# A change to a kernel

A Trainium2 kernel in Tile. Each change is traced through the code before it is run; then its result is given, and at the end why.

## The inputs

The reference program's inputs, by name, type and shape:

~~~text
x: float32 [16, 256, 256]
ctx_1024: float32 [16, 120, 256]
g_xattn: float32 [1]
g_ffn: float32 [1]
L0_xattn_pe: float32 [512, 64]
L0_xattn_W_in: float32 [256, 256]
L0_xattn_b_in: float32 [256]
L0_xattn_g_ln: float32 [256]
L0_xattn_beta_ln: float32 [256]
L0_xattn_Wp1: float32 [64, 320]
L0_xattn_bp1: float32 [320]
L0_xattn_Wp2: float32 [320, 256]
L0_xattn_bp2: float32 [256]
L0_xattn_a: float32 [1]
L0_xattn_g1: float32 [256]
L0_xattn_be1: float32 [256]
L0_xattn_W1a: float32 [256, 512]
L0_xattn_b1a: float32 [512]
L0_xattn_W1b: float32 [512, 256]
L0_xattn_b1b: float32 [256]
L0_xattn_g2: float32 [256]
L0_xattn_be2: float32 [256]
L0_xattn_W2a: float32 [256, 512]
L0_xattn_b2a: float32 [512]
L0_xattn_W2b: float32 [512, 256]
L0_xattn_b2b: float32 [256]
L0_ffn_Wm: float32 [256, 256]
L0_ffn_bm: float32 [256]
L0_ffn_expert_emb: float32 [32, 16]
L0_ffn_W1: float32 [16, 32, 128]
L0_ffn_b1: float32 [16, 128]
L0_ffn_W2: float32 [16, 128, 32]
L0_ffn_b2: float32 [16, 32]
L0_ffn_Wo: float32 [256, 256]
L0_ffn_bo: float32 [256]
~~~

## The kernel

This version passes the check below. Parts that the changes do not touch are left out, as marked.

~~~python
from contextlib import ExitStack
from functools import partial
from itertools import chain
import concourse.bass as bass
import concourse.tile as tile
from concourse import mybir
from concourse.masks import make_identity
from concourse._compat import with_exitstack
FP = mybir.dt.float32
FR = mybir.dt.float32r
I32 = mybir.dt.int32
AF = mybir.ActivationFunctionType
ALU = mybir.AluOpType
AX = mybir.AxisListType
PSUM = bass.MemoryType.PSUM
DRAM = bass.MemoryType.DRAM
P = 128
B, L, D = 16, 256, 256
S = 120
SH = S // 2
SQ = SH // 2
LF = 512
DPOS = 64
DP1 = DPOS + D
DFF = 2 * D
NM = DFF // P
H, HD, E, I = 8, 32, 16, 128
NT = B * L // P
NB = 8
TB = 512
EPS = 1e-5
PW = 320
CH = 8
NK = P // CH
KST = 3 * HD + 2
GE = 2
AHEAD = 2
COPIES = 4
LOG2E = 1.4426950408889634
MAGIC = 1.5 * 2**23 + 127
EXP2 = (-0.00132646, 0.00967162, -0.05550735, 0.2402224, -0.69314698)
GUESS = 0.703952253
CUBIC = 0.375 ** 0.5
NH = 3
WIN = L + SQ
N1 = 4
XB = 5
FINISH = 8 * 3 * D
ROUTE = 12 * TB + 6 * TB
MLP = 24 * TB + 12 * NM * D
IDLE = 2 * TB
PARTS = 1, 1, 1
HALVES = ("turn", "first", "turn", "first"), ("conv", "second", "conv", "second")
PREPARE = 20
LAG = 2
LOAD = E + 2
LASTS = 20, 20
SWITCH = 16, 16
COLS, at = {}, 0
# ... lines 60 to 65 left out
NCOL = at
ROWS_Z = {n: i * D for i, n in enumerate(("b_in", "g_ln", "beta_ln"))}
ROWS = {n: i * D for i, n in enumerate(("b1b", "b2b", "bo"))}
NROW = 3 * D
# ... lines 70 to 73 left out
):
    nc = tc.nc
    dram = ctx.enter_context(tc.tile_pool(name="dram", bufs=1, space=DRAM))
    base = ctx.enter_context(tc.tile_pool(name="base", bufs=1))
    const = ctx.enter_context(tc.tile_pool(name="const", bufs=1))
    small = ctx.enter_context(tc.tile_pool(name="small", bufs=2))
    x_tiles = x.rearrange("(t p) d -> p t d", p=P)
    out_tiles = out.rearrange("(t p) d -> p t d", p=P)
    cv = const.tile([P, NCOL], FP, name="cv")
    ident = const.tile([P, P], FP, name="ident")
    rev = const.tile([P, E], FP, name="rev")
    Y = const.tile([P, NT, D], FP, name="Y")
    mv1 = const.tile([P, NT, 2], FP, name="mv1")
    mv2 = const.tile([P, NT, 2], FP, name="mv2")
    mv3 = const.tile([P, NT, 2], FP, name="mv3")
    def col(name, i=0, n=P):
        c = COLS[name] + i
        return cv[0:n, c : c + 1]
    def scalar(name, func):
        t = const.tile([P, 1], FP, name=f"s_{name}")
        nc.scalar.activation(t, col(name), func)
        return t
    def split(hi, lo, src, scale, eng=None):
        eng = eng or nc.vector
        eng.tensor_scalar(hi, src, scale, None, ALU.mult)
        nc.vector.scalar_tensor_tensor(lo, src, scale, hi.bitcast(FP), ALU.mult, ALU.subtract)
    def rsqrt_eps(*args, **kwargs):
        gen = rsqrt_some(*args, **kwargs)
        try:
            while True:
                next(gen)
        except StopIteration as e:
            return e.value
    def rsqrt_some(name, v, n, parts=P, twice=False, pool=small, bufs=2):
        m = 2 * n if twice else n
        ve, r, t = (
            pool.tile([P, m], FP, name=f"{name}_{k}", tag=f"{name}_{k}", bufs=bufs)[0:parts]
# ... lines 111 to 131 left out
    def stats(mv, i, src, parts=P):
        st = small.tile([P, 6], FP, name="bn", tag="bn", bufs=4)[0:parts]
        nc.vector.bn_stats(st, src)
        nc.vector.bn_aggr(mv[0:parts, i, :], st)
    def offset(mean, r, n):
        off = small.tile([P, n], FP, name="off", tag=f"off{n}", bufs=4 if n == 4 else 2)
        nc.vector.scalar_tensor_tensor(off, mean, -1.0, r, ALU.mult, ALU.mult)
        return off
    def normed(dst, src, mv, t0, r, off=None):
        mean = mv[:, t0 : t0 + 4, 0]
        for j in range(4):
            c = slice(j, j + 1)
            if off is not None:
                nc.scalar.activation(
                    dst[:, j, :], src[:, j, :], AF.Identity, bias=off[:, c], scale=r[:, c]
                )
            else:
                nc.vector.tensor_scalar(
                    dst[:, j, :], src[:, j, :], mean[:, c], r[:, c], ALU.subtract, ALU.mult
                )
    def parted(dst, src, row, n):
        for j in range(0, 4, 4 // n):
            k = slice(j, j + 4 // n)
            nc.gpsimd.tensor_tensor(
                dst[:, k, :], src[:, k, :], row.unsqueeze(1).to_broadcast([P, 4 // n, D]), ALU.add
            )
    def three(out, pairs):
        n = len(pairs)
        for i, ((l_hi, l_lo), (r_hi, r_lo)) in enumerate(pairs):
            for j, (l, r) in enumerate(((l_hi, r_hi), (l_hi, r_lo), (l_lo, r_hi))):
                nc.tensor.matmul(
                    out=out, lhsT=l, rhs=r, start=(i == 0 and j == 0),
                    stop=(i == n - 1 and j == 2),
                )
    def shift_through(ps, w, be, b, dst):
        for m in range(NM):
            for k in range(2):
                nc.tensor.matmul(
                    out=ps[:, m : m + 1], lhsT=w[:, k, bass.ts(m, P)], rhs=col(be, k),
                    start=(k == 0), stop=(k == 1),
                )
            yield
        c = COLS[b]
        nc.vector.tensor_tensor(dst, ps[:, 0:NM], cv[:, c : c + NM], ALU.add)
    def pair(pool, name, shape, bufs=1):
        return tuple(
            pool.tile(shape, FR, name=f"{name}_{k}", tag=f"{name}_{k}", bufs=bufs)
            for k in ("hi", "lo")
        )
    def turn(job, bank, place=None):
        job.nt = place or pair(base, "nt", [P, 2, TB])
        for k in range(2):
            ps = bank("turn")
            for j in range(4):
                nc.tensor.transpose(ps[:, bass.ts(j, P)], job.n[:, j, bass.ts(k, P)], ident)
            hi, lo = (t[:, k] for t in job.nt)
            nc.scalar.copy(hi, ps)
            nc.vector.tensor_tensor(lo, ps, hi.bitcast(FP), ALU.subtract)
            yield 4 * P
    def project(ps, job, w, m):
        hi, lo = job.nt
        c = bass.ts(m, P)
        three(ps, [((w[0][:, k, c], w[1][:, k, c]), (hi[:, k], lo[:, k])) for k in range(2)])
    def first(job, bank, w, b, bh, by_table):
        job.s = []
        for m in range(NM):
            ps = bank("first")
            project(ps, job, w, m)
            if job.room:
                hi, lo, f = job.room(m)
            else:
                hi, lo = pair(s_in[0], "s", [P, TB], s_in[1])
                f = base.tile([P, TB], FP, name="silu", tag="silu", bufs=2)
            job.s.append((hi, lo))
            if by_table:
                nc.scalar.activation(hi, ps, AF.Silu, bias=b[:, m : m + 1])
                nc.scalar.activation(f, ps, AF.Silu, bias=b[:, m : m + 1])
            else:
                nc.scalar.activation(f, ps, AF.Tanh, bias=bh[:, m : m + 1], scale=0.5)
                nc.vector.tensor_scalar(f, f, 0.5, 0.5, ALU.mult, ALU.add)
                nc.vector.scalar_tensor_tensor(f, ps, b[:, m : m + 1], f, ALU.add, ALU.mult)
                nc.vector.tensor_copy(hi, f)
            eng = nc.vector if by_table and (m >= NM // 2 or job.by_vector) else nc.gpsimd
            eng.tensor_tensor(lo, f, hi.bitcast(FP), ALU.subtract)
            yield 6 * TB
    def second(job, bank, v, done, wide, bias=None):
        s = job.s
        def part(ps, j2, j, k, halves, whole):
            c = bass.ts(2 * j2 + j, P)
            for i, (l, r) in halves:
                nc.tensor.matmul(
                    out=ps[:, j, :], lhsT=s[k][l][:, c], rhs=v[r][:, k],
                    start=(k == 0 and i == 0 and not (whole and (j or bias))),
                    stop=(k == NM - 1 and i == 2 and not (whole and not j)),
                )
        halves = tuple(enumerate(((0, 0), (0, 1), (1, 0))))
        def two():
            return bank("second").rearrange("p (j d) -> p j d", j=2)
        if wide:
            both = [two(), two()]
            if bias:
                for ps in both:
                    nc.tensor.matmul(
                        out=ps, lhsT=bias[0], rhs=bias[1].unsqueeze(1).to_broadcast([2 * HD, 2, D]),
                        start=True, stop=False,
                    )
            for k in range(NM):
                for h in (halves[:2], halves[2:]):
                    for j in range(4):
                        part(both[j // 2], j // 2, j % 2, k, h, True)
                if k < NM - 1:
                    yield
            for j2 in range(2):
                done(j2, both[j2])
            yield
            return
        for j2 in range(2):
            ps = two()
            for j in range(2):
                for k in range(NM):
                    part(ps, j2, j, k, halves, False)
                if j == 0:
                    yield 3 * NM * D
            done(j2, ps)
            yield 3 * NM * D
    class Mlp2:
        def __init__(self, i, room=None):
            self.i, self.room, self.by_vector = i, room, False
        def stats(self):
            for t in range(4 * self.i, 4 * self.i + 4):
                stats(mv2, t, Y[:, t, :])
        def norms(self, *more):
            t0, jobs = 4 * self.i, (self, *more)
            n = 4 * len(jobs)
            r = rsqrt_eps(f"r2{n}", mv2[:, t0 : t0 + n, 1], n)
            for k, job in enumerate(jobs):
                job.r = r[:, 4 * k : 4 * k + 4]
        def load(self):
            t0 = 4 * self.i
            self.x = base.tile([P, 4, D], FP, name="xr", tag="xr")
            nc.sync.dma_start(self.x, x_tiles[:, t0 : t0 + 4, :])
        def prep(self, pool=base, name="n"):
            t0 = 4 * self.i
            self.n = pool.tile([P, 4, D], FP, name=name, tag=name)
            off = offset(mv2[:, t0 : t0 + 4, 0], self.r, 4) if self.i else None
            normed(self.n, Y[:, t0 : t0 + 4, :], mv2, t0, self.r, off)
        def stream(self):
            t0 = 4 * self.i
            nc.vector.scalar_tensor_tensor(
                self.x, Y[:, t0 : t0 + 4, :], tgx, self.x, ALU.mult, ALU.add
            )
            parted(self.x, self.x, tb2b, PARTS[0])
        def first(self, bank):
            return first(self, bank, w2, b2f, b2h, self.i < 2)
        def second(self, bank):
            t0 = 4 * self.i
            def done(j2, ps):
                y = Y[:, t0 + 2 * j2 : t0 + 2 * j2 + 2, :]
                nc.vector.scalar_tensor_tensor(
                    y, ps, tgx, self.x[:, 2 * j2 : 2 * j2 + 2, :], ALU.mult, ALU.add
                )
                for j in (t0 + 2 * j2, t0 + 2 * j2 + 1):
                    stats(mv3, j, Y[:, j, :])
            return second(self, bank, v2, done, self.i < 2)
# ... lines 296 to 310 left out
    NG = 4 * H
    grp = [P, NG, E]
    g_d = {}
    class Route:
        def __init__(self, i):
            self.i = i
        def norms(self):
            t0 = 4 * self.i
            self.r = rsqrt_eps("r3", mv3[:, t0 : t0 + 4, 1], 4)
        def prep(self):
            t0 = 4 * self.i
            y = Y[:, t0 : t0 + 4, :]
            self.n = base.tile([P, 4, D], FP, name="n", tag="n")
            off = offset(mv3[:, t0 : t0 + 4, 0], self.r, 4) if self.i else None
            normed(self.n, y, mv3, t0, self.r, off)
        def shift(self):
            y = Y[:, 4 * self.i : 4 * self.i + 4, :]
            parted(y, y, tbo, PARTS[2])
        def first(self, bank):
            self.t = pair(route, "t", [P, 2, TB])
            self.td = dram.tile([2, 2, P, TB], FP, name="t_d", tag="t_d", bufs=2)
            for q in range(2):
                hi, lo = (t[:, q] for t in self.t)
                ps = bank("first")
                project(ps, self, wm, q)
                nc.scalar.activation(hi, ps, AF.Identity, bias=col("bm", q))
                nc.vector.scalar_tensor_tensor(
                    lo, ps, col("bm", q), hi.bitcast(FP), ALU.add, ALU.subtract
                )
                for k, t in enumerate((hi, lo)):
                    nc.sync.dma_start(self.td[q, k], t.bitcast(FP))
                yield 6 * TB
        def second(self, bank):
            ps = bank("second")
            pairs = [((bd[0][:, q], bd[1][:, q]), tuple(t[:, q] for t in self.t)) for q in range(2)]
            three(ps, pairs)
            yield from self.choose(ps)
        def choose(self, ps):
            lg = route.tile([P, TB], FP, name="gt", tag="gt")
            nc.vector.transpose(lg, ps)
            lg = lg.rearrange("p (g e) -> p g e", e=E)
            def t3(name):
                return route.tile(grp, FP, name=name, tag=name)
            def t2(name):
                return small.tile([P, NG], FP, name=name, tag=name, bufs=1)
            def wide(t):
                return t.unsqueeze(2).to_broadcast(grp)
# ... lines 358 to 394 left out
            gt = route.tile([P, TB], FP, name="gt", tag="gt")
            nc.vector.transpose(gt, self.ex.rearrange("p g e -> p (g e)"))
            yield
            gd = dram.tile([H, COPIES, E, TB], FP, name="g_d", tag="g_d", bufs=2)
            for k in range(COPIES):
                nc.sync.dma_start(gd[:, k], gt)
            g_d[self.i] = gd
    def some(gen, n=1):
        for _ in range(n):
            next(gen, None)
    def fetch_gates(n, t):
        per = 2 * E // GE
        i, q, e = n // per, n % per // (E // GE), n % (E // GE) * GE
        src = bass.AP(
            tensor=g_d[i].tensor, offset=g_d[i].offset + (4 * q * COPIES * E + e) * TB,
            ap=[[E * TB, 4 * COPIES], [0, HD // COPIES], [1, GE * TB]],
        )
        nc.sync.dma_start(t.rearrange("p e t -> p (e t)"), src)
    def load_stacks(i, td):
        for q in range(2):
            t = stacks[(2 * i + q) % 3]
            for part, k in enumerate((0, 1, 0)):
                nc.sync.dma_start(
                    t[bass.ts(part, HD)].bitcast(FP), td[q, k].rearrange("(h r) t -> r h t", r=HD)
                )
    def lay_some(job, j):
        v = job.lay.rearrange("p j d -> p (j d)").rearrange("p (b j t) -> p b j t", j=4, t=HD)
        for k in range(j, j + 2):
            nc.vector.transpose(v[:, :, k, :], job.n[:, k, :])
    def lay_down(job):
        job.laid = dram.tile([2 * P, TB], FP, name="laid_d", tag="laid_d", bufs=4)
        for a in range(4):
            nc.sync.dma_start(
                job.laid.rearrange("(b i) (a c) -> a i b c", i=HD, a=4)[a],
                job.lay[bass.ts(a, HD)]
                .rearrange("p j d -> p (j d)")
                .rearrange("p (b c) -> p b c", c=P),
            )
    def fetch(job):
        t = base.tile([P, 4, D], FP, name="n", tag="n")
        job.turned = t.rearrange("p j d -> p (j d)").rearrange("p (k c) -> p k c", k=2)
        nc.sync.dma_start(job.turned, job.laid.rearrange("(k f) c -> f k c", k=2))
    with ExitStack() as ph:
        banks = {
            name: ph.enter_context(tc.tile_pool(name=f"b_{name}", bufs=2, space=PSUM))
            for name in ("turn", "first", "second", "conv")
        }
        def bank(name):
            return banks[name].tile([P, TB], FP, name=f"b_{name}", tag=f"b_{name}")
        first_p = ph.enter_context(tc.tile_pool(name="first_p", bufs=1, side="right"))
        early = ph.enter_context(tc.tile_pool(name="early", bufs=2, side="right"))
        s_in = early, NM + 2
        cst = ph.enter_context(ExitStack())
        conv_p = cst.enter_context(tc.tile_pool(name="conv_p", bufs=1, side="right"))
        front_st = ph.enter_context(ExitStack())
        front = front_st.enter_context(tc.tile_pool(name="front", bufs=1))
        zn = conv_p.tile([P, P // 2, 2, 3 * B], FP, name="zn")
        w1 = tuple(first_p.tile([P, 2, DFF], FR, name=f"w1_{k}", bufs=1) for k in ("hi", "lo"))
        v1 = tuple(first_p.tile([P, NM, D], FR, name=f"v1_{k}", bufs=1) for k in ("hi", "lo"))
        filt_d = dram.tile([D, 2 * PW], FP, name="filt_d")
        xs, hankel = {}, {}
        bc = front.tile([P, NROW], FP, name="bc", bufs=1)
        def row(name):
            return bc[:, ROWS[name] : ROWS[name] + D]
        def load_x(i):
            if i in (2, 3):
                xs[i] = conv_p.tile([P, 4, D], FP, name="xt", tag="xt", bufs=2)
            else:
                xs[i] = early.tile([P, 4, D], FP, name="xb", tag="xb", bufs=XB - 2)
            queue = nc.gpsimd if i > 1 else nc.sync
            queue.dma_start(xs[i], x_tiles[:, 4 * i : 4 * i + 4, :])
        def hank_tile():
            return conv_p.tile([P, CH * WIN], FP, name="hk", tag="hk", bufs=NH)
# ... lines 468 to 480 left out
        def staged(src, k, n, queue):
            t = first_p.tile([P, 4 * D], FP, name="stage", tag="stage", bufs=2)
            t = t.rearrange("p (k n) -> p k n", n=n)[:, 0:k]
            queue.dma_start(t, src)
            return t
# ... lines 486 to 496 left out
        w_in = front.tile([P, 2, D], FP, name="w_in")
# ... lines 498 to 505 left out
        def load_ctx(g, queue=nc.scalar):
            queue.dma_start(ctx_sb[g], ctx_r[:, :, bass.ts(g, 4 * P)])
        load_ctx(0)
        b_in = front.tile([P, D], FP, name="b_in")
        nc.scalar.dma_start(b_in, rows_z[0:D].partition_broadcast(P))
        gz = front.tile([P, 2, P], FP, name="gz")
# ... lines 512 to 532 left out
        ones = front.tile([P, 8 * TB // P], FR, name="ones")
        nc.gpsimd.memset(ones.bitcast(FP), 1.0)
        nc.scalar.copy(ones, ones.bitcast(FP))
        unit = dram.tile([P, 8 * TB // P], FP, name="unit")
        pick = early.tile([2 * HD, P], FR, name="pick", bufs=1)
# ... lines 538 to 541 left out
        low = slice(HD, 2 * HD)
        def two_parts(t, src):
            nc.vector.tensor_copy(t, src[0 : 2 * HD])
            nc.vector.tensor_tensor(t[low], src[low], t[low].bitcast(FP), ALU.subtract)
        pick_z = front.tile([P, P], FR, name="pick_z")
# ... lines 547 to 552 left out
        both = front.tile([P, P], FP, name="both")
# ... lines 554 to 559 left out
        for w in (w_in[:, 0], w_in[:, 1], b_in):
            mean = front.tile([P, 1], FP, name="w_mean", tag="w_mean", bufs=3)
# ... lines 562 to 564 left out
        bz = front.tile([P, P], FR, name="bz")
# ... lines 566 to 571 left out
        b1_in = early.tile([2 * HD, D], FR, name="b1_in", bufs=1)
        two_parts(b1_in, row("b1b"))
        nc.gpsimd.memset(zn[:, :, :, B : 2 * B], 0.0)
        filt = front.tile([P, 2, 2, PW], FP, name="filt")
        nc.gpsimd.memset(filt, 0.0)
        ea = scalar("a", AF.Exp)
        nea = const.tile([P, 1], FP, name="nea")
# ... lines 579 to 609 left out
        ss = front.tile([P, 32], FP, name="ss")
        class Context:
            def __init__(self, half):
                self.half = half
            def product(self):
                self.ss = ss[:, bass.ts(self.half, 16)]
                for t in range(4):
# ... lines 617 to 631 left out
                    sq = front.tile([P, 4, P], FP, name="sq", tag="sq")
# ... lines 633 to 641 left out
        def context_root(half):
            c = bass.ts(half, 16)
            var = bank("turn")[:, 0:16]
            nc.tensor.matmul(out=var, lhsT=both, rhs=ss[:, c], start=True, stop=True)
            return rsqrt_eps("rz", var, 16, pool=front)
# ... lines 647 to 666 left out
        def roots(first, last):
            for _ in some_roots(first, last):
                pass
        def some_roots(first, last):
            n, t = 4 * (last - first), slice(4 * first, 4 * last)
            r = yield from rsqrt_some(f"r1{first}", mv1[:, t, 1], n, twice=True, pool=early, bufs=1)
            both = [(r[:, k : k + n], offset(mv1[:, t, 0], r[:, k : k + n], n)) for k in (n, 0)]
            for i in range(first, last):
                c = bass.ts(i - first, 4)
                root[i] = [(r[:, c], off[:, c]) for r, off in both]
        def early_roots(first, last):
            for i in range(first, last):
                waits = 6 if i >= XB else 0
                while i not in xs:
                    yield
                for _ in range(waits):
                    yield
                for j in range(4):
                    stats(mv1, 4 * i + j, xs[i][:, j, :])
                    if j % 2:
                        yield
            yield from some_roots(first, last)
            yield
        class Mlp1:
            room, by_vector = None, False
            def __init__(self, i):
                self.i = i
            def norms(self):
                i = self.i
                self.x = xb = xs[i]
                if i < 2:
                    for j in range(4):
                        stats(mv1, 4 * i + j, xb[:, j, :])
                    roots(i, i + 1)
            def prep(self):
                self.prep_n()
                self.prep_x()
            def prep_n(self):
                i, xb = self.i, self.x
                r, off = root[i][0]
                self.n = early.tile([P, 4, D], FP, name="n1", tag="n1")
                normed(self.n, xb, mv1, 4 * i, r, off if i > N1 else None)
            def prep_x(self):
                r, off = root[self.i][1]
                normed(self.x, self.x, mv1, 4 * self.i, r, off)
            def first(self, bank):
                return first(self, bank, w1, b1f, None, True)
            def second(self, bank):
                def done(j2, ps):
                    nonlocal done_b
                    xb = self.x[:, 2 * j2 : 2 * j2 + 2, :]
                    t = 4 * self.i + 2 * j2
                    y = Y[:, t : t + 2, :]
                    d = done_k * CH
                    def part(t, c):
                        return t.rearrange("p j (g d) -> p j g d", g=2)[:, :, :, c]
                    was, to_be = slice(0, d), slice(d, P)
                    if d:
                        x_c, y_c = part(xb, was), part(y, was)
                        nc.vector.tensor_tensor(x_c, part(ps, was), x_c, ALU.add)
                        nc.gpsimd.tensor_tensor(y_c, x_c, y_c, ALU.mult)
                    if d < P:
                        nc.vector.tensor_tensor(
                            part(y, to_be), part(ps, to_be), part(xb, to_be), ALU.add
                        )
                    done_b += 1
                return second(self, bank, v1, done, True, (pick, b1_in))
        y4 = Y.rearrange("p (b h) (g d) -> p h b g d", h=2, g=2)
        turned = {}
        def conv_mm(n):
            hk = hankel.pop(n)
            outs = [bank("conv") for g in range(2)]
            t = conv_p.tile([P, 2, L], FP, name="cvs", tag="cvs", bufs=2)
            for i in range(4):
                e, k = i // 2, i % 2
                for g, ps in enumerate(outs):
                    rows = slice(g * hw, g * hw + SH)
                    for c in range(4):
                        nc.tensor.matmul(
# ... lines 746 to 749 left out
                        )
            for g, ps in enumerate(outs):
                nc.scalar.copy(t[:, g], ps[:, 0:L])
            turned[n] = t
            if n + NH < NK:
                load_hankel(n + NH)
        def conv_turn(n):
            nonlocal done_k
            t = turned.pop(n)
            ps = bank("turn")
            for h in range(2):
                for g in range(2):
# ... lines 762 to 773 left out
        def conv():
            for k in range(NK):
                conv_mm(k)
                if k:
                    conv_turn(k - 1)
                yield
            conv_turn(NK - 1)
            yield
        b1f, b2f, b2h = (const.tile([P, NM], FP, name=n) for n in ("b1f", "b2f", "b2h"))
        def gained(t, g, w):
            for k in range(2):
                split(w[0][:, k], w[1][:, k], t[:, k], col(g, k))
        m0 = Mlp1(0)
        Context(0).product()
        for _ in context_norm(0, context_root(0), range(2, 16, 3)):
# ... lines 789 to 794 left out
        gained(w1a, "g1", w1)
        nc.scalar.copy(v1[0], w1b)
        nc.gpsimd.tensor_tensor(v1[1], w1b, v1[0].bitcast(FP), ALU.subtract)
        jobs = [m0] + [Mlp1(i) for i in range(1, NB)]
        jobs[1].norms()
        jobs[1].prep()
        for _ in shift_through(bank("first"), w1a, "be1", "b1a", b1f):
            pass
        for _ in turn(m0, bank):
            pass
        m0.by_vector = True
        rest = context_norm(1, rz, range(2))
        some(rest, 7)
        for m, _ in enumerate(m0.first(bank)):
            some(rest, 5)
        for i in range(2, XB):
            load_x(i)
        t_w2 = staged(W2a.rearrange("(c p) n -> p c n", p=P), 2, DFF, nc.gpsimd)
        t_v2 = staged(W2b.rearrange("(c p) n -> p c n", p=P), NM, D, nc.gpsimd)
        tb2b = const.tile([P, D], FP, name="tb2b")
        nc.vector.tensor_scalar(tb2b, row("b2b"), tgx, None, ALU.mult)
        tbo = const.tile([P, D], FP, name="tbo")
        nc.vector.tensor_scalar(tbo, row("bo"), tgf, None, ALU.mult)
        front_st.close()
        late = ctx.enter_context(tc.tile_pool(name="late", bufs=1))
        w2 = pair(late, "w2", [P, 2, DFF])
        v2 = pair(late, "v2", [P, NM, D])
        def halves(parts, src):
            nc.scalar.copy(parts[0], src)
            nc.gpsimd.tensor_tensor(parts[1], src, parts[0].bitcast(FP), ALU.subtract)
        def early_weights():
            yield from shift_through(bank("first"), t_w2, "be2", "b2a", b2f)
            nc.vector.tensor_scalar(b2h, b2f, 0.5, None, ALU.mult)
            yield
            gained(t_w2, "g2", w2)
            yield
            halves(v2, t_v2)
            yield
        def units(t):
            nc.sync.dma_start(
                t[3 * HD : KST].rearrange("p h t -> p (h t)").bitcast(FP),
                unit.rearrange("(r p) c -> r (p c)", r=2),
            )
        def late_weights():
            t_wm = staged(Wm.rearrange("(c p) n -> p c n", p=P), 2, D, nc.sync)
            t = first_p.tile([P, 4 * D], FP, name="stage", tag="stage", bufs=2)
            t = t.rearrange("p (q c) -> p q c", c=P)[:, 0:2]
            nc.gpsimd.memset(t, 0.0)
            for q in range(2):
                for g in range(4):
                    nc.sync.dma_start(t[bass.ts(g, HD), q, bass.ts(4 * q + g, E)], emb)
            yield
            halves(wm, t_wm)
            halves(bd, t)
            yield
            ts = []
            for q in range(2):
                ee = slice(8 * q, 8 * q + 8)
                t = first_p.tile([P, 4 * D], FP, name="stage", tag="stage", bufs=2)
                t = t.rearrange("p (e i) -> p e i", i=I)[0:KST]
                for g in range(3):
                    nc.sync.dma_start(t[bass.ts(g, HD)], W1[ee].rearrange("e h i -> h e i"))
                for k in range(2):
                    nc.sync.dma_start(
                        t[3 * HD + k : 3 * HD + k + 1], b1[ee].unsqueeze(0)
                    )
                ts.append((wst[0:KST, ee], t))
            nc.sync.dma_start(w2s, W2.rearrange("e i o -> i e o"))
            yield
            low = slice(2 * HD, 3 * HD + 1)
            for w, t in ts:
                nc.scalar.copy(w, t)
                nc.gpsimd.tensor_tensor(w[low], t[low], w[low].bitcast(FP), ALU.subtract)
            yield
            t = staged(Wo.rearrange("(c p) n -> p c n", p=P), 2, D, nc.sync)
            yield
            halves(wo, t)
            yield
        side, weights, since = conv(), chain(early_roots(2, 3), early_roots(3, XB), early_weights(), early_roots(XB, NB)), 0
        def mixed(gen, n=9):
            nonlocal since
            for _ in range(n):
                if next(gen, gen) is gen:
                    break
                since += 1
                if since % 2 == 0:
                    some(side)
                some(weights, 1 + (since % 2 if since < 24 else 0))
        def mlps1(first, last):
            for n in range(first, last):
                job, nxt, soon = (jobs[k] if k < NB else None for k in (n, n + 1, n + 2))
                if soon:
                    soon.norms()
                rest = job.second(bank)
                mixed(rest, 1)
                if nxt:
                    mixed(turn(nxt, bank))
                ahead = nxt.first(bank) if nxt else iter(())
                for gen in (rest, ahead, rest, ahead):
                    mixed(gen, 1)
                mixed(rest)
                if n < 2:
                    load_x(n + XB)
                elif n == 2:
                    xs[NB - 1] = conv_p.tile([P, 4, D], FP, name="xt", tag="xt", bufs=2)
                    nc.gpsimd.dma_start(xs[NB - 1], x_tiles[:, 4 * (NB - 1) :, :])
                if n < last - 1:
                    soon.prep_n()
                else:
                    some(side, NK + 1)
                    whole(weights)
                    mlp20.stats()
                mixed(ahead)
                if n < last - 1:
                    soon.prep_x()
            mlp20.norms()
        def whole(*gens):
            for gen in gens:
                for _ in gen:
                    pass
# ... lines 915 to 917 left out
        late2 = ctx.enter_context(tc.tile_pool(name="late2", bufs=1))
        route = ctx.enter_context(tc.tile_pool(name="route", bufs=1))
        wm = pair(late2, "wm", [P, 2, D])
        bd = pair(late2, "bd", [P, 2, P])
        wst = late2.tile([P, E, I], FR, name="wst")
        wo = pair(late2, "wo", [P, 2, D])
        w2s = late2.tile([I, E, HD], FP, name="w2s")
        stacks = [late2.tile([P, 4, TB], FR, name=f"stack{k}") for k in range(3)]
        def last_bank(_):
            return bank("conv")
        def room(m):
            f = route.tile([P, TB], FP, name="silu0", tag=("c", "d")[m % 2])
            return stacks[0][:, m], stacks[1][:, m], f
        place = tuple(stacks[2][:, 2 * k : 2 * k + 2] for k in range(2))
        mlp20.room = room
        routes = {i: Route(i) for i in range(1, NB)}
        mlps = {i: Mlp2(i) for i in range(2, NB)}
        weights = late_weights()
        mlp20.prep()
        some(weights)
        mlp20.load()
        mlp20.stream()
        whole(jobs[4].second(bank))
        load_x(NB - 1)
        jobs[5].norms()
        jobs[5].prep()
        some(weights)
        whole(turn(mlp20, last_bank, place))
        whole(turn(jobs[5], bank))
        some(weights)
        ahead = jobs[5].first(bank)
        mlp21.stats()
        whole(mlp20.first(last_bank))
        mlps[2].stats()
        some(ahead, 2)
        mlp21.norms(mlps[2])
        mlp21.prep(early, "n1")
        whole(mlp20.second(last_bank))
        mlp21.load()
        for t in stacks[:2]:
            units(t)
        whole(ahead)
        route0.norms()
        route0.prep()
        rest = jobs[5].second(bank)
        whole(rest)
        jobs[6].norms()
        jobs[6].prep()
        whole(turn(route0, last_bank, place))
        whole(turn(mlp21, bank))
        whole(route0.first(last_bank))
        jobs[7].norms()
        jobs[7].prep_n()
        route0.shift()
        mlp21.stream()
        ahead = mlp21.first(bank)
        some(ahead, 2)
        whole(turn(jobs[6], bank, place))
        def lay(job):
            job.lay = early.tile([P, 4, D], FP, name="n1", tag="n1")
            for j in (0, 2):
                lay_some(job, j)
            lay_down(job)
        def behind_it():
            yield from ahead
            yield from turn(jobs[7], bank)
            jobs[7].prep_x()
            yield from mlp21.second(bank)
            yield from jobs[6].first(bank)
            free.append(place)
            a, m = routes[1], mlps[2]
            a.norms()
            a.prep()
            rest, soon = jobs[6].second(bank), jobs[7].first(bank)
            for gen in (rest, soon, rest, soon, rest):
                yield next(gen)
            lay(a)
            some(weights)
            yield
            yield from rest
            m.prep()
            for _ in soon:
                some(stats_3)
                yield
            some(weights)
            lay(m)
            fetch(m)
            nc.scalar.activation(gelu, cv[:, 0:1], AF.Gelu)
            some(weights)
            for _ in jobs[7].second(bank):
                some(stats_3)
                yield
        def early_stats(first, last):
            for t in range(4 * first, 4 * last):
                stats(mv2, t, Y[:, t, :])
                if t % 2:
                    yield
        stats_3 = early_stats(3, 7)
        gelu = small.tile([P, 1], FP, name="gelu", tag="gelu", bufs=1)
        free, rest = [], behind_it()
        for n, _ in enumerate(route0.second(last_bank)):
            if n == 0:
                load_stacks(0, route0.td)
                some(rest)
            some(rest)
        while not free:
            some(rest)
        first_gates = [stacks[2][:, 2 * k : 2 * k + 2].bitcast(FP) for k in range(2)]
        for n, t in enumerate(first_gates):
            fetch_gates(n, t)
        whole(rest)
        whole(stats_3)
        whole(weights)
    with ExitStack() as ph:
        hps_p, eo_p, aux_p = (
            ph.enter_context(tc.tile_pool(name=name, bufs=2, space=PSUM))
            for name in ("hps", "eo", "aux")
        )
        hid_p = ph.enter_context(tc.tile_pool(name="hid", bufs=6, side="right"))
        exps = ph.enter_context(tc.tile_pool(name="exps", bufs=1, side="right"))
        combs, gates, due, now = {}, {}, {}, 0
        def later(d, f, *args):
            due.setdefault(now + d, []).append(partial(f, *args))
        def spawn(d, gen):
            def go():
                if next(gen, gen) is not gen:
                    later(1, go)
            later(d, go)
        def bank():
            return aux_p.tile([P, TB], FP, name="aux", tag="aux")
        def load_gates(n):
            t = exps.tile([P, GE, TB], FP, name="gates", tag="gates", bufs=AHEAD + 1)
            fetch_gates(n, t)
            gates[n] = t
        def hidden(i, q, e, g2):
            st = stacks[(2 * i + q) % 3]
            ps = hps_p.tile([I, 2, TB], FP, name="hps", tag="hps")
            for g in range(2):
                nc.tensor.matmul(
                    out=ps[:, g, :], lhsT=wst[0:KST, e, :], rhs=st[0:KST, 2 * g2 + g, :],
                    start=True, stop=True,
                )
            t = hid_p.tile([I, 2, TB], FP, name="hid", tag="hid")
            nc.scalar.activation(t, ps, AF.Gelu)
            return t
        def combine(n, i, q, e, hid):
            gs = gates[n // GE][:, e % GE, :]
            if e % GE == GE - 1:
                gates.pop(n // GE)
            eo = eo_p.tile([P, TB], FP, name="eo", tag="eo")
            for g in range(4):
                nc.tensor.matmul(
                    out=eo[bass.ts(g, HD)], lhsT=w2s[:, e, :], rhs=hid[g // 2][:, g % 2, :],
                    start=True, stop=True,
                )
            if e == 0:
                combs[i, q] = exps.tile([P, TB], FP, name="comb", tag="comb", bufs=2)
            comb = combs[i, q]
            to = comb if e == 0 else exps.tile([P, TB], FP, name="part", tag="part", bufs=2)
# ... lines 1077 to 1081 left out
        def parts_of(i, q, comb):
            high, low = combs[i, q] = pair(exps, "split", [P, TB], 2)
            nc.vector.tensor_copy(high, comb)
            eng = nc.gpsimd if i + 1 < NB else nc.vector
            eng.tensor_tensor(low, comb, high.bitcast(FP), ALU.subtract)
        def finish(i):
            for j2 in range(2):
                ps = bank().rearrange("p (j d) -> p j d", j=2)
                for j in range(2):
                    c = bass.ts(2 * j2 + j, P)
                    three(ps[:, j, :], [
                        (tuple(t[:, c] for t in combs[i, q]), (wo[0][:, q], wo[1][:, q]))
                        for q in range(2)
                    ])
                    if j:
                        later(1, finished, i, j2, ps)
                    yield
        def finished(i, j2, ps):
            t0 = 4 * i + 2 * j2
            yy = Y[:, t0 : t0 + 2, :]
            nc.vector.scalar_tensor_tensor(yy, ps, tgf, yy, ALU.mult, ALU.add)
            later(1, nc.sync.dma_start, out_tiles[:, t0 : t0 + 2, :], yy)
        def half(ps, job, w, m, k):
            hi, lo = job.nt
            c = bass.ts(m, P)
            for j, (l, r) in enumerate(((0, hi), (1, hi), (0, lo))):
                nc.tensor.matmul(
                    out=ps, lhsT=w[l][:, k, c], rhs=r[:, k],
                    start=(k == 0 and j == 0), stop=(k == 1 and j == 2),
                )
        def heads(job):
            job.t = pair(route, "t", [P, 2, TB])
            job.td = dram.tile([2, 2, P, TB], FP, name="t_d", tag="t_d", bufs=2)
            for q in range(2):
                ps = bank()
                for k in range(2):
                    half(ps, job, wm, q, k)
                    if k:
                        later(1, headed, job, q, ps)
                    yield
        def headed(job, q, ps):
            hi, lo = (t[:, q] for t in job.t)
            nc.scalar.activation(hi, ps, AF.Identity, bias=col("bm", q))
            nc.vector.scalar_tensor_tensor(
                lo, ps, col("bm", q), hi.bitcast(FP), ALU.add, ALU.subtract
            )
            for k, t in enumerate((hi, lo)):
                later(1 + k, nc.sync.dma_start, job.td[q, k], t.bitcast(FP))
        def logits(job):
            ps = bank()
            for q in range(2):
                rs = tuple(t[:, q] for t in job.t)
                for j, (l, r) in enumerate(((0, 0), (0, 1), (1, 0))):
                    nc.tensor.matmul(
                        out=ps, lhsT=bd[l][:, q], rhs=rs[r], start=(q == 0 and j == 0),
                        stop=(q == 1 and j == 2),
                    )
                if q:
                    spawn(1, job.choose(ps))
                yield
        def layer(job):
            job.s = []
            for m in range(NM):
                ps = bank()
                for k in range(2):
                    half(ps, job, w2, m, k)
                    if k:
                        later(1, silu, job, m, ps)
                    yield
        def silu(job, m, ps):
            f, u = (base.tile([P, TB], FP, name=n, tag="silu", bufs=2) for n in ("silu", "u"))
            nc.scalar.activation(f, ps, AF.Tanh, bias=b2h[:, m : m + 1], scale=0.5)
            nc.scalar.activation(u, ps, AF.Identity, bias=b2h[:, m : m + 1], scale=0.5)
            hi, lo = pair(exps, "s", [P, TB], NM)
            job.s.append((hi, lo))
            nc.vector.scalar_tensor_tensor(f, f, 1.0, u, ALU.add, ALU.mult)
            nc.vector.tensor_copy(hi, f)
            nc.gpsimd.tensor_tensor(lo, f, hi.bitcast(FP), ALU.subtract)
        def layer2(job):
            for j2 in range(2):
                ps = bank().rearrange("p (j d) -> p j d", j=2)
                for j in range(2):
                    c = bass.ts(2 * j2 + j, P)
                    for k in range(NM):
                        for i, (l, r) in enumerate(((0, 0), (0, 1), (1, 0))):
                            nc.tensor.matmul(
                                out=ps[:, j, :], lhsT=job.s[k][l][:, c], rhs=v2[r][:, k],
                                start=(k == 0 and i == 0), stop=(k == NM - 1 and i == 2),
                            )
                        if k == NM - 1 and j:
                            later(1, gated, job, j2, ps)
                        if k % 2:
                            yield
        def gated(job, j2, ps):
            t0 = 4 * job.i + 2 * j2
            nc.vector.scalar_tensor_tensor(
                Y[:, t0 : t0 + 2, :], ps, tgx, job.x[:, 2 * j2 : 2 * j2 + 2, :], ALU.mult, ALU.add
            )
            for j in range(2):
                later(1, stats, mv3, t0 + j, Y[:, t0 + j, :])
        def norm_some(job, mv, j):
            t0 = 4 * job.i + j
            for k in range(2):
                nc.vector.tensor_scalar(
                    job.n[:, j + k, :], Y[:, t0 + k, :], mv[:, t0 + k, 0:1],
                    job.r[:, j + k : j + k + 1], ALU.subtract, ALU.mult,
                )
        def normal(job, mv):
            job.n = base.tile([P, 4, D], FP, name="n", tag="n")
            norm_some(job, mv, 0)
            yield
            norm_some(job, mv, 2)
            job.lay = exps.tile([P, 4, D], FP, name="laid", tag="laid")
            lay_some(job, 0)
            yield
            lay_some(job, 2)
            later(1, lay_down, job)
        def split_laid(job):
            job.nt = pair(base, "nt", [P, 2, TB])
            for k in range(2):
                hi, lo = (t[:, k].rearrange("p (j a t) -> p j a t", j=4, t=HD) for t in job.nt)
                src = job.turned[:, k].rearrange("p (a j t) -> p j a t", j=4, t=HD)
                nc.vector.tensor_copy(hi, src)
                nc.gpsimd.tensor_tensor(lo, src, hi.bitcast(FP), ALU.subtract)
                yield
        def stream(job):
            t0 = 4 * job.i
            job.x = base.tile([P, 4, D], FP, name="xr", tag="xr")
            nc.sync.dma_start(job.x, x_tiles[:, t0 : t0 + 4, :])
            for _ in range(3):
                yield
            for j in range(0, 4, 2):
                v = job.x[:, j : j + 2, :]
                nc.vector.scalar_tensor_tensor(
                    v, Y[:, t0 + j : t0 + j + 2, :], tgx, v, ALU.mult, ALU.add
                )
                yield
                nc.gpsimd.tensor_tensor(
                    v, v, tb2b.unsqueeze(1).to_broadcast([P, 2, D]), ALU.add
                )
        def shifted(job):
            for j in range(4):
                t = 4 * job.i + j
                nc.gpsimd.tensor_tensor(Y[:, t, :], Y[:, t, :], tbo, ALU.add)
                yield
        def late_stats():
            yield from early_stats(7, NB)
            r = yield from rsqrt_some("r2", mv2[:, 12:NT, 1], NT - 12)
            for i in range(3, NB):
                mlps[i].r = r[:, 4 * i - 12 : 4 * i - 8]
        def begun(i):
            a, m, m3 = routes.get(i + 1), mlps.get(i + 2), mlps.get(i + 3)
            if i == 0:
                at = {"split": 6, "heads": range(8, 12), "logits": (12, 13)}
                yield (0,), partial(spawn, 0, split_laid(m))
                yield (2,), partial(fetch, a)
                yield (15,), partial(spawn, 0, shifted(a))
                yield (8,), partial(spawn, 0, stream(m))
                yield (1,), partial(spawn, 0, late_stats())
                yield sorted(2 * (2, 3, 4, 5)), layer(m)
                yield range(18, 26), layer2(m)
            else:
                at = {"split": 5, "heads": range(7, 11), "logits": (11, 12)}
                if a:
                    yield (2,), partial(fetch, a)
                    yield (15,), partial(spawn, 0, shifted(a))
                if m:
                    yield range(0, 4), layers.pop(i + 2)
                    yield (8,), partial(spawn, 0, stream(m))
                    yield range(18, 26), layer2(m)
                yield (4, 5, 13, 14), finish(i - 1)
            if a:
                yield (at["split"],), partial(spawn, 0, split_laid(a))
                yield at["heads"], heads(a)
                yield at["logits"], logits(a)
                if i == 0:
                    yield (E - LAG + 1,), lambda: units(stacks[2])
                yield (E - LAG + 1,), lambda: load_stacks(i + 1, a.td)
            if m:
                yield (28,), lambda: spawn(0, rooted(routes[i + 2]))
            if m3:
                yield (8,), partial(spawn, 0, normal(m3, mv2))
                yield (22,), partial(fetch, m3)
                yield (25,), partial(spawn, 0, split_laid(m3))
                layers[i + 3] = layer(m3)
                yield range(28, 32), layers[i + 3]
        layers = {}
        def rooted(job):
            job.norms()
            yield
            yield from normal(job, mv3)
        def run_due():
            for f in due.pop(now, ()):
                f()
        gates.update(enumerate(first_gates))
        per = 2 * E
        steps = [(i, q, e) for i in range(NB) for q in range(2) for e in range(E)]
        hids = {n: [hidden(*steps[n], g2) for g2 in range(2)] for n in range(LAG)}
        for n, step in enumerate(steps):
            now = n
            i, s = n // per, n % per
            if s == 0:
                at_step = {}
                for when, what in begun(i):
                    for w in when:
                        at_step.setdefault(w, []).append(what)
            more = n + LAG < len(steps)
            if more:
                hids[n + LAG] = [hidden(*steps[n + LAG], 0)]
            combine(n, *step, hids.pop(n))
            if more:
                hids[n + LAG].append(hidden(*steps[n + LAG], 1))
            if n % GE == GE - 1 and n // GE + AHEAD < len(steps) // GE:
                load_gates(n // GE + AHEAD)
            run_due()
            for what in at_step.get(s, ()):
                if callable(what):
                    what()
                else:
                    next(what)
            run_due()
        for _ in range(2):
            now += 1
            run_due()
        whole(finish(NB - 1))
        for _ in range(3):
            now += 1
            run_due()
def kernel(**inputs):
    import numpy as np
    import concourse.bacc as bacc
    from concourse.bass_utils import run_bass_kernel_spmd
    given = {k: np.asarray(v) for k, v in inputs.items()}
    xa = {k[len("L0_xattn_") :]: v for k, v in given.items() if k.startswith("L0_xattn_")}
    ff = {k[len("L0_ffn_") :]: v for k, v in given.items() if k.startswith("L0_ffn_")}
    cols = np.zeros((P, NCOL), np.float32)
    def put(name, v):
        v = v.reshape(-1, v.shape[-1]) if v.ndim > 1 else v.reshape(-1, min(P, v.shape[0]))
        cols[: v.shape[1], COLS[name] : COLS[name] + v.shape[0]] = v.T
    put("bp1", xa["bp1"][: 2 * P])
# ... lines 1322 to 1325 left out
    put("b2", np.tile(ff["b2"], (1, P // HD)))
# ... lines 1327 to 1335 left out
    args = {
# ... lines 1337 to 1347 left out
        "W2": ff["W2"],
        "Wo": ff["Wo"],
    }
    nc = bacc.Bacc("TRN2", target_bir_lowering=False, num_devices=1)
    arrays, aps = {}, []
    for name, a in args.items():
        a = np.ascontiguousarray(a)
        arrays[f"in_{name}"] = a
        aps.append(
            nc.dram_tensor(
# ... lines 1358 to 1360 left out
    aps.append(nc.dram_tensor("out_0", (B * L, D), FP, kind="ExternalOutput").ap())
    with tile.TileContext(nc, schedule_with_timeline_sim=True) as tc:
        block_kernel(tc, *aps)
    r = run_bass_kernel_spmd(nc, [arrays], core_ids=[0])
    return r.results[0]["out_0"].reshape(B, L, D)
~~~

## The check

Each version is built for the chip and then run in the instruction-level simulator with its race detector on. The run must end, and the outputs must be finite and agree with the reference within bounds. A version can fail by a data race, a semaphore race, a deadlock, NaN or inf, wrong values, a read of memory that it has not written, or a refusal by the build. The simulator fills memory that was never written with NaN and refuses most reads of bytes that still belong to an earlier tile. Tile gives a tile its slot at its first write; tiles of one tag take their slots in the order in which the code first writes them, while other ready work may be reordered; a deadlock over slots is found when the kernel is built.

## Change 1, to the kernel above

~~~diff
--- before.py
+++ after.py
@@ -847,8 +847,7 @@
             halves(wm, t_wm)
             halves(bd, t)
             yield
-            ts = []
-            for q in range(2):
+            def experts(q):
                 ee = slice(8 * q, 8 * q + 8)
                 t = first_p.tile([P, 4 * D], FP, name="stage", tag="stage", bufs=2)
                 t = t.rearrange("p (e i) -> p e i", i=I)[0:KST]
@@ -858,17 +857,21 @@
                     nc.sync.dma_start(
                         t[3 * HD + k : 3 * HD + k + 1], b1[ee].unsqueeze(0)
                     )
-                ts.append((wst[0:KST, ee], t))
-            nc.sync.dma_start(w2s, W2.rearrange("e i o -> i e o"))
-            yield
-            low = slice(2 * HD, 3 * HD + 1)
-            for w, t in ts:
+                return wst[0:KST, ee], t
+            def experts_split(w, t):
+                low = slice(2 * HD, 3 * HD + 1)
                 nc.scalar.copy(w, t)
                 nc.gpsimd.tensor_tensor(w[low], t[low], w[low].bitcast(FP), ALU.subtract)
-            yield
-            t = staged(Wo.rearrange("(c p) n -> p c n", p=P), 2, D, nc.sync)
-            yield
-            halves(wo, t)
+            t_wo = staged(Wo.rearrange("(c p) n -> p c n", p=P), 2, D, nc.sync)
+            some_experts = experts(0)
+            nc.sync.dma_start(w2s, W2.rearrange("e i o -> i e o"))
+            yield
+            halves(wo, t_wo)
+            t = experts(1)
+            yield
+            experts_split(*some_experts)
+            yield
+            experts_split(*t)
             yield
         side, weights, since = conv(), chain(early_roots(2, 3), early_roots(3, XB), early_weights(), early_roots(XB, NB)), 0
         def mixed(gen, n=9):
@@ -942,20 +945,21 @@
         jobs[5].norms()
         jobs[5].prep()
         some(weights)
+        whole(turn(jobs[5], bank))
+        ahead = jobs[5].first(bank)
+        some(ahead, 2)
         whole(turn(mlp20, last_bank, place))
-        whole(turn(jobs[5], bank))
         some(weights)
-        ahead = jobs[5].first(bank)
         mlp21.stats()
         whole(mlp20.first(last_bank))
         mlps[2].stats()
-        some(ahead, 2)
         mlp21.norms(mlps[2])
         mlp21.prep(early, "n1")
         whole(mlp20.second(last_bank))
         mlp21.load()
         for t in stacks[:2]:
             units(t)
+        some(weights)
         whole(ahead)
         route0.norms()
         route0.prep()
@@ -983,7 +987,11 @@
             yield from turn(jobs[7], bank)
             jobs[7].prep_x()
             yield from mlp21.second(bank)
-            yield from jobs[6].first(bank)
+            soon = jobs[6].first(bank)
+            for n, _ in enumerate(soon):
+                if n == 1:
+                    some(weights)
+                yield
             free.append(place)
             a, m = routes[1], mlps[2]
             a.norms()
@@ -992,7 +1000,6 @@
             for gen in (rest, soon, rest, soon, rest):
                 yield next(gen)
             lay(a)
-            some(weights)
             yield
             yield from rest
             m.prep()
@@ -1003,7 +1010,6 @@
             lay(m)
             fetch(m)
             nc.scalar.activation(gelu, cv[:, 0:1], AF.Gelu)
-            some(weights)
             for _ in jobs[7].second(bank):
                 some(stats_3)
                 yield
@@ -1019,7 +1025,7 @@
             if n == 0:
                 load_stacks(0, route0.td)
                 some(rest)
-            some(rest)
+            some(rest, 2 if n < 3 else 1)
         while not free:
             some(rest)
         first_gates = [stacks[2][:, 2 * k : 2 * k + 2].bitcast(FP) for k in range(2)]
@@ -1232,13 +1238,13 @@
         def begun(i):
             a, m, m3 = routes.get(i + 1), mlps.get(i + 2), mlps.get(i + 3)
             if i == 0:
-                at = {"split": 6, "heads": range(8, 12), "logits": (12, 13)}
+                at = {"split": 7, "heads": range(9, 13), "logits": (13, 14)}
                 yield (0,), partial(spawn, 0, split_laid(m))
                 yield (2,), partial(fetch, a)
                 yield (15,), partial(spawn, 0, shifted(a))
                 yield (8,), partial(spawn, 0, stream(m))
                 yield (1,), partial(spawn, 0, late_stats())
-                yield sorted(2 * (2, 3, 4, 5)), layer(m)
+                yield (2, 3, 4, 4, 5, 5, 6, 7), layer(m)
                 yield range(18, 26), layer2(m)
             else:
                 at = {"split": 5, "heads": range(7, 11), "logits": (11, 12)}
~~~

### Trace

1. The hunks, in order.
   - Hunk 1 reorders `late_weights`. The order of "stage" tiles (first_p, bufs=2) becomes wm, bd, wo, experts 0, experts 1, where wo used to be last. It touches `wst`, `wo` and `w2s`.
   - Hunk 2 puts `turn(jobs[5])` and two trips of `jobs[5].first` before `turn(mlp20, ...)`, and adds a `some(weights)` after `units`. It touches base "nt", early "s", base "silu", and banks turn, first and conv.
   - Hunk 3 expands `yield from jobs[6].first(bank)` into a loop with `some(weights)` at n == 1.
   - Hunks 4 and 5 remove two `some(weights)`.
   - Hunk 6 advances `rest` twice for n < 3.
   - Hunk 7 moves the i == 0 schedule: split 7, heads 9..12, logits 13, 14, layer at 2,3,4,4,5,5,6,7.

2. New names. `experts(q)` returns `wst[0:KST, ee], t`, and `experts_split(*some_experts)` unpacks that into `w, t`. `ee`, `t` and `low` are local to the helpers. `t = experts(1)` in the generator reuses the name of the bd tile, already consumed by `halves(bd, t)`. `t_wo` comes from `staged` and is read by `halves(wo, t_wo)`. Every name is bound before it is used.

3. Do the two stage slots suffice? wm and bd take both, and `halves(wm, t_wm)` and `halves(bd, t)` read them in segment 2. Segment 3 writes wo and experts 0, with both earlier readers already emitted. Segment 4 emits `halves(wo, t_wo)` and then the DMAs of experts 1, which need wo's slot. Its readers, a scalar copy and a gpsimd subtract, come earlier in the code. Experts 0 stays live until segment 5. At most two tiles are live, so no slot cycle forms.

4. Who writes the experts' bytes? Rows 0..95 come from three DMAs of 32 and rows 96, 97 from the b1 DMAs, so all of KST = 98 is written. The split copies 0..97 to `wst[0:KST, ee]`, then writes rows 64..96 from gpsimd. These are the old operands, SBUF only. `hidden` reads `wst[0:KST, e, :]` in the next phase.

5. Are all segments run? Calls are: after `mlp20.prep` (segment 1), after `jobs[5].prep` (2), after `turn(mlp20, ...)` (3), after `units` (4), at n == 1 inside `jobs[6].first` (5), and the kept call before `lay(m)` (6). `whole(weights)` drains the remainder. wm and bd are split in segment 2, before `route0.first` reads wm and `route0.second` reads bd. wo is read only in `finish`.

6. `turn(jobs[5])` first: is base "nt" free? mlp20 uses `place`, i.e. stacks[2], so its turn never needs "nt". jobs[4] is at its `second`, which reads `job.s` and not `nt`. The next "nt" user is `turn(mlp21, bank)`, after `whole(ahead)` has emitted the last projections of jobs[5]. The slot changes hands in code order.

7. The "s" tags have NM + 2 = 6 slots. `whole(jobs[4].second(bank))` precedes the hunk, so jobs[4]'s four tiles have emitted readers. Two tiles of jobs[5] fit, and the other two come at `whole(ahead)`. mlp20's halves go to `stacks[0][:, m], stacks[1][:, m]` and its temporary to route tags "c" and "d", so "s" and "silu" are not shared with it. Banks turn/first serve jobs[5], and conv serves mlp20. No PSUM tile is left unread, because each trip emits its readers before yielding.

8. "n1" in early has two slots: jobs[5].n, then mlp21.n. `jobs[6].prep()` needs the first, whose reader is now emitted even earlier. mlp20.n in base "n" is read by `turn(mlp20, ...)` before `route0.prep()` takes "n". That order holds.

9. Hunk 3: the local loop has four trips, m = 0..3. At n == 1 segment 5 runs; it touches neither `place` nor "s". `free.append(place)` still follows the exhausted generator, so all reads of stacks[2] as jobs[6].nt are emitted before the flag is set.

10. Hunk 6: can `rest` overrun something? Before `free` it has 2 yields of mlp21.first, 2 of jobs[7]'s turn, 4 of the wide mlp21.second and 4 of jobs[6].first. That is 12, so the thirteenth advance sets `free`. Running past it is harmless for stacks[2]: jobs[7].nt is in base, and nothing later names `place`. The generator's own order still puts `mlp21.second` before `a.norms()`, and jobs[6].second before stats_3 can reach job 6. `fetch_gates` for the first gates follows the whole loop over `route0.second`, at whose end `g_d[0]` is set. `choose` is partly left out; its printed tags "gt" are in route, which behind_it does not allocate from.

11. Hunk 7, step by step for i = 0. `split_laid(m)` emits k=0 at step 0 and k=1 at step 1. `layer(m)` makes eight advances: m0 at 2,3; m1 at 4,4; m2 at 5,5; m3 at 6,7. Silu calls run at 4, 5, 6, 8. At step 4 the first `run_due` runs silu 0 before m1 begins, so two aux banks suffice; heads start at 9, after silu 3.

12. At step 7 both the last `half` of m3 and `spawn(0, split_laid(a))` occur. Could the split overwrite "nt" first? `at_step[7]` holds layer first, since `begun` yields layer before split, and the spawn only enqueues for the closing `run_due`. The eighth `half` therefore precedes the new tile's first write.

13. base "n": `normal(m3, mv2)` is spawned at step 8 and allocates "n", held by a.turned. split_laid(a) k=0 runs at the end of step 7, and `later(1, go)` puts k=1 in due[8], popped by the first `run_due` of step 8. The normal generator starts in the closing one. The last read of a.turned is thus emitted before the new "n" is written. This margin is now the smallest possible, but closed.

14. Heads at 9..12 read both k of nt, emitted by step 8. `headed` runs at 11 and 13. Logits q=0 at 13 reads t[:,0]; q=1 at 14 reads t[:,1], written in the first `run_due` of 13. split m3 at 25 is after heads' last read at 12. Layer2 starts at 18 with all four `job.s` entries appended by 8.

15. `choose` of route 1 now starts at 15 instead of 14. `g_d[1]` is first needed when n//2 + 2 = 16, at n = 29, before that step's `run_due`. The assignment must be emitted by step 28, allowing at most 13 yields before the final segment. The yields in the omitted lines of `choose` are not visible, so this stays a small open chance of a missing key at build. At i ≥ 1 the start is unchanged at 13.

16. Weighing: no printed line gives an unordered access or a slot cycle. The riskiest new access is the write of "n" by `normal` at step 8 against split_laid(a)'s k=1 read, closed by `later(1, go)` in `spawn` together with the first `run_due()` of step 8. The unseen length of `choose` is the remaining doubt. The forecast is that the version passes.

Verdict before the run: it passes the check (chance of passing: 90 in 100).

### Result

The version passed the check. It also gave the right result on a Trainium2 chip.

## Why change 1 passed

A near version deadlocked:

~~~text
DeadlockException: Deadlock detected!
Tile gates_3599 (needed by I-3600, InstDMACopy from kernel.py::412) is waiting for a slot of tag 'gates' (without tag= or offset=, a tile's tag is its name) of pool 'exps' (bufs=3); all of that tag's slots are held by gates_3410, gates_3473, gates_3535.
Tile nt_hi_3513 (needed by I-3515, InstTensorCopy from kernel.py::1210) is waiting for a slot of tag 'nt_hi' (without tag= or offset=, a tile's tag is its name) of pool 'base' (bufs=1); all of that tag's slots are held by nt_hi_3330.
If the tiles on a line above must be live at the same time, raise bufs= for their tag or give some of them another tag.
[cut]
~~~

From that version to this one:

~~~diff
--- before.py
+++ after.py
@@ -1239,5 +1239,5 @@
             a, m, m3 = routes.get(i + 1), mlps.get(i + 2), mlps.get(i + 3)
             if i == 0:
-                at = {"split": 6, "heads": range(8, 12), "logits": (12, 13)}
+                at = {"split": 7, "heads": range(9, 13), "logits": (13, 14)}
                 yield (0,), partial(spawn, 0, split_laid(m))
                 yield (2,), partial(fetch, a)
@@ -1245,5 +1245,5 @@
                 yield (8,), partial(spawn, 0, stream(m))
                 yield (1,), partial(spawn, 0, late_stats())
-                yield (2, 3, 4, 5, 6, 7, 14, 15), layer(m)
+                yield (2, 3, 4, 4, 5, 5, 6, 7), layer(m)
                 yield range(18, 26), layer2(m)
             else:
~~~

The riskiest place is the single "nt" slot of `base`. `layer(m)` reads `m.nt` in eight advances, and `split_laid(a)` writes a new pair under the same tag. With `(2, 3, 4, 4, 5, 5, 6, 7)` the last `half` is emitted at step 7. `"split": 7` spawns the writer into the closing `run_due()` of that step, after the layer's entry in `at_step`. All readers of the old pair therefore come first, and `heads` starts at 9.

The near version kept the split at 6 and ran the layer at 2 to 7, then 14 and 15. The new pair was asked for at step 6, while three advances (7, 14, 15) still had to read the old one. The message matches: `nt_hi_3513` waits on the slot held by `nt_hi_3330`, with bufs=1. The cycle closes through the heads at 8 to 11. They need the new pair, and their "aux" tiles must be first written before the "aux" tile of the fourth layer part, which reads the old pair. The full "gates" tag is likely a consequence, since the message is cut.

The rule, from the message and the check's statement on slots: a one-slot tile's last reader must not stand behind work that needs the next tile. The kernel before the change met it with `sorted(2 * (2, 3, 4, 5))`, which ends at 5, before the split at 6.

The trace in hindsight. Step 12 decided it: it asked whether the split could take "nt" before the eighth `half`, and closed that with the order of `at_step[7]` and the closing `run_due`. Recounted, the silu calls do run at 4, 5, 6 and 8, and `heads` reads at 9 to 12. Step 16 ranked the "n" slot of step 13 as riskiest, while the near run failed on "nt"; both were closed from printed lines. Step 15 rested on the left-out part of `choose`; the build and run settle that `g_d[1]` is set in time, its limit of 13 yields being correct.

To carry over. When a step table moves readers of a tile whose tag has one slot, list the last step that reads the old tile and the step that first writes the next, and within a shared step check the order in which both are emitted.
